# A change to a kernel

A Trainium2 kernel in raw Bass. Each change is traced through the code before it is run; then its result is given, and at the end why.

## The inputs

From the reference program:

~~~python
kernel_name = 'mk_conv_seq_d4_conv_nhwc96_r2_2deded'
~~~

The reference program's inputs, by name, type and shape:

~~~text
x: float32 [8, 64, 64, 48]
L0_conv_w_qkv: float32 [48, 144]
L0_conv_b_qkv: float32 [144]
L0_conv_w_ln: float32 [48, 48]
L0_conv_b_ln: float32 [48]
L0_conv_bn_gamma: float32 [48]
L0_conv_bn_beta: float32 [48]
L0_conv_bn_mean: float32 [48]
L0_conv_bn_var: float32 [48]
L0_conv_w1: float32 [1, 1, 96, 96]
L0_conv_b1: float32 [96]
L0_conv_w2: float32 [3, 3, 96, 96]
L0_conv_b2: float32 [96]
L0_conv_w3: float32 [1, 1, 96, 48]
L0_conv_b3: float32 [48]
L1_conv_dw_kernel: float32 [3, 3, 1, 48]
L1_conv_dw_bias: float32 [48]
L1_conv_pw_kernel: float32 [1, 1, 48, 48]
L1_conv_pw_bias: float32 [48]
L1_conv_gamma: float32 [48]
L1_conv_beta: float32 [48]
L1_conv_moving_mean: float32 [48]
L1_conv_moving_var: float32 [48]
L2_conv_Wr: float32 [48, 4]
L2_conv_br: float32 [4]
L2_conv_Wpw: float32 [4, 48, 192]
L2_conv_bpw: float32 [4, 192]
L2_conv_Wdw: float32 [4, 3, 3, 192]
L2_conv_bdw: float32 [4, 192]
L2_conv_Wpwl: float32 [4, 192, 48]
L2_conv_bpwl: float32 [4, 48]
L2_conv_g1: float32 [192]
L2_conv_b1: float32 [192]
L2_conv_m1: float32 [192]
L2_conv_v1: float32 [192]
L2_conv_g2: float32 [192]
L2_conv_b2: float32 [192]
L2_conv_m2: float32 [192]
L2_conv_v2: float32 [192]
L2_conv_g3: float32 [48]
L2_conv_b3: float32 [48]
L2_conv_m3: float32 [48]
L2_conv_v3: float32 [48]
L3_conv_dw_kernel: float32 [3, 3, 1, 48]
L3_conv_dw_bias: float32 [48]
L3_conv_pw_kernel: float32 [1, 1, 48, 48]
L3_conv_pw_bias: float32 [48]
L3_conv_gamma: float32 [48]
L3_conv_beta: float32 [48]
L3_conv_moving_mean: float32 [48]
L3_conv_moving_var: float32 [48]
~~~

## The kernel

This version passes the check below. Parts that the changes do not touch are left out, as marked.

~~~python
from contextlib import ExitStack
import concourse.bass as bass
from concourse import mybir
F32 = mybir.dt.float32
F32R = mybir.dt.float32r
ALU = mybir.AluOpType
ACT = mybir.ActivationFunctionType
AX = mybir.AxisListType
IMAGES, H, W, C = 8, 64, 64, 48
C2 = 2 * C
TOKENS = H * W
PAIRS = H // 2
HALF = TOKENS // 2
STEP = 2
RUN = PAIRS // STEP
EXPERTS = 4
M = 192
M1 = 128
M2 = M - M1
TAPS = 9
WP = W + 2
BANK = 512
CHUNKS = TOKENS // BANK
PCHUNKS = HALF // BANK
ROWS = BANK // W
Q_AT, X_AT, ONE_AT, K_AT, TOK = 0, C, 2 * C, 2 * C + 1, 3 * C + 1
ODD_AT = 64
P2 = ODD_AT + C
# ... lines 29 to 39 left out
U_ROWS = U_WDW + EXPERTS * TAPS
Y_DW, Y_DWB, Y_B1, Y_B3 = 0, 2 * TAPS, 2 * TAPS + 2, 2 * TAPS + 4
Y_ALL = Y_B3 + 1
E_BOTTOM, E_OTHER, E_ALL = M1, M1 + M2, M1 + 3 * M2
SPARE = ODD_AT - C
# ... lines 45 to 48 left out
X_LOADS, STORES = 3 * STEP, 2 * STEP
Y1_BUFFERS = 3
PIECES = 4
# ... lines 52 to 58 left out
        sem, each, nth = self.readers[k - 2]
# ... lines 60 to 66 left out
        self.sem, self.each = sem, each
    def begin(self, engine, image):
        self.engine, self.image, self.k = engine, image, 0
# ... lines 70 to 75 left out
def columns(ap, offset, dims):
    return bass.AP(ap.tensor, ap.offset + offset, [list(ap.ap[0])] + [list(d) for d in dims])
# ... lines 78 to 80 left out
def conv_chain_kernel(nc, a, out):
    ctx = ExitStack()
    with ctx:
        def sb(name, shape, dt=F32):
            return ctx.enter_context(nc.sbuf_tensor(name, shape, dt))
        def sem(name):
            return ctx.enter_context(nc.semaphore(name))
# ... lines 88 to 104 left out
        w2_h, w2_l = sb("w2_h", [128, TAPS, C2], F32R), sb("w2_l", [C2, TAPS, C2], F32R)
# ... lines 106 to 114 left out
        s1, s2, u, r = (sb(n, [128, k, 2 * RUN]) for n, k in (("s1", 2), ("s2", 1), ("u", 2), ("r", 1)))
# ... lines 116 to 120 left out
        dyn = sb("dyn", [128, Y_ALL])
        routed = sb("routed", [P2, M])
        wk, mean_b = routed[0:C2, :], routed[:, 0:128]
        ew_h, ew_l = (sb(n, [C2, E_ALL], F32R) for n in ("ew_h", "ew_l"))
        mixed = sb("mixed", [128, 2 * C])
        pk = mixed[:, :].rearrange("p (c f) -> p c f", c=2)
        prod = mixed[:, 0:Y_ALL * EXPERTS].rearrange("p (y e) -> p y e", e=EXPERTS)
        pc = sb("pc", [128, 3, C])
# ... lines 129 to 136 stand in the diff
        v = sb("v", [P2, 2, BANK])
        a_parts = {n: sb(f"a_parts{n}", [128, 2, PAIRS + 2, WP], F32R) for n in (L1, L3)}
        a_h, a_l = ({n: a_parts[n][0:P2, part, :, :] for n in (L1, L3)} for part in range(2))
        b_parts = y1_parts[:, :, 1:PAIRS + 1, :]
        x2 = [sb(f"x2_{name}", [C2, HALF], F32R) for name in ("even", "odd")]
        x2_h, x2_l = (y1_parts[0:P2, part, PAIRS + 1:H + 1, 1:W + 1] for part in range(2))
        h1a = sb("h1a", [128, H + 2, WP])
        h1b = sb("h1b", [128, PAIRS + 2, WP])
        dwa = sb("dwa", [128, H, W])
        dwb = sb("dwb", [128, PAIRS, W])
# ... lines 147 to 152 left out
        def scratch(partitions, width):
            at = scratch_used[0]
            scratch_used[0] += width
            assert scratch_used[0] <= (H + 2) * WP
            return h1a_flat[0:partitions, at:at + width]
# ... lines 158 to 167 left out
        w2_f, wt_f = scratch(128, TAPS * C2), scratch(P2, 6 * C2)
        w2_two_f, w2_one_f = scratch(128, 3 * C2), scratch(128, 3 * C2)
        col96, colm = scratch(P2, T_ROWS), scratch(128, 2 * U_ROWS).rearrange("p (c u) -> p c u", c=2)
        banks = [ctx.enter_context(nc.psum_tensor(f"bank{n}", [128, BANK], F32)) for n in range(8)]
# ... lines 172 to 185 left out
        xq_ready, y1_slope, y1_max, y1h_ready, y1l_ready, y1l_last = (
            sem(n) for n in ("xq_ready", "y1_slope", "y1_max", "y1h_ready", "y1l_ready", "y1l_last"))
# ... lines 188 to 191 left out
        tap1_ready, edge_cleared = sem("tap1_ready"), sem("edge_cleared")
        last_third_copied, thirds_copied = sem("last_third_copied"), [sem(f"thirds_copied{p}") for p in range(PIECES)]
        diag_ready, taps_done = sem("diag_ready"), sem("taps_done")
        h1b_ready, h1a_ready, h2_ready = (sem(n) for n in ("h1b_ready", "h1a_ready", "h2_ready"))
        v3_ready, ah3_ready, al3_ready = (sem(n) for n in ("v3_ready", "ah3_ready", "al3_ready"))
        sync_waits = sem("sync_waits")
        outc_ready, ot_ready, stored = sem("outc_ready"), sem("ot_ready"), sem("stored")
        attn_chain, attn2_chain = Chain(sem("attn_chain"), 5), Chain(sem("attn2_chain"), 2)
# ... lines 200 to 206 stand in the diff
                      + [(gt_ready, 2, 2), (w1_ready, 1, 1)]
                      + [(xq_ready, CHUNKS, n + 1) for n in range(CHUNKS)])
        B_W3, B_L1, B_RW, B_HALO, B_E = 0, (4, 5, 6, 7), 8, 9, 10
        ring_b = Ring(banks[2:4], [(v_ready, PCHUNKS, n + 1) for n in range(PCHUNKS)]
                      + [(x2_ready, PCHUNKS, n + 1) for n in range(PCHUNKS)]
                      + [(rwz_ready, 1, 1), (h1b_ready, 6, 2)]
                      + [(h1b_ready, 6, n + 3) for n in range(4)] + [(h1a_ready, 8, n + 1) for n in range(8)])
        C_1, C_2 = 0, 8
        ring_c = Ring(banks[4:6], [(y1_max, CHUNKS, n + 1) for n in range(CHUNKS)]
                      + [(y2_ready, CHUNKS, n + 1) for n in range(CHUNKS)])
        D_P, D_L3, D_OUT = 0, (4, 5, 7, 9), (6, 8, 10, 11)
        ring_d = Ring(banks[6:8], [(ah3_ready, PCHUNKS, n + 1) for n in range(PCHUNKS)]
                      + [(outc_ready, PCHUNKS, 1), (outc_ready, PCHUNKS, 2), (ot_ready, 4, 1), (outc_ready, PCHUNKS, 3),
                         (ot_ready, 4, 2), (outc_ready, PCHUNKS, 4), (ot_ready, 4, 3), (ot_ready, 4, 4)], first_free=True)
# ... lines 221 to 230 stand in the diff
                r0 = n * UNIT_ROWS
                return h1b, dwb[:, r0:r0 + UNIT_ROWS, :], 1, r0
            r0 = (n - OTHER_UNITS) * UNIT_ROWS
            return h1a, dwa[:, r0:r0 + UNIT_ROWS, :], 0, r0
# ... lines 235 to 250 stand in the diff
        tap_diag = tok[:, :, :, :].rearrange("p b i c -> p (b i c)")[:, 0:TAPS * 128]
        loads, first_loads = [], []
        def load(dst, src):
            loads.append((dst, src))
        def both(table, r0, rows, src):
            return columns(table[r0:r0 + rows, :], 0, [[ODD_AT, 2], [1, C]]), twice(src)
# ... lines 257 to 285 left out
        for par in range(2):
            half, apart = slice(par * C, (par + 1) * C), slice(par * ODD_AT, par * ODD_AT + C)
            for n, name in ((L1, "L1_conv_pw_kernel"), (L3, "L3_conv_pw_kernel")):
                load(columns(pw[n][apart, :], 0, [[ODD_AT, 2], [1, C]]), twice(a[name].rearrange("a b i o -> (a b i) o")))
            wpw_src = a["L2_conv_Wpw"].rearrange("e c m -> c e m")
            load(wpw[half, :, :], wpw_src)
# ... lines 292 to 301 left out
        for r0, rows, src in ((U_BPW, EXPERTS, a["L2_conv_bpw"]), (U_BDW, EXPERTS, a["L2_conv_bdw"]),
                              (U_WDW, EXPERTS * TAPS, a["L2_conv_Wdw"].rearrange("e h w m -> (e h w) m"))):
            load(tab192[r0:r0 + rows, :], src)
        cleared_tiles = [w1b, w2_one_f, tab96, w3p, pw[L1], pw[L3], wr]
        def y1_tokens(k):
            return y1[:, k % Y1_BUFFERS, :].rearrange("p (j w) -> p j w", w=W)
        def y1_view(tile, k):
            r0 = 1 + 2 * ROWS * (k // 2) + k % 2
            return tile[:, r0:r0 + 2 * ROWS - 1:2, 1:W + 1]
        def tokens(at, outer=()):
            return columns(tok[:, :, :, :], at, [*outer, [TOK, 2 * RUN], [1, C]])
        def token(par, i, at, n):
            return tok[:, par, i, at:at + n]
        def after(engine, semaphore, value):
            if not isinstance(value, int) or value > 0:
                engine.wait_ge(semaphore, value)
        marks = {}
        H1B_WRITES, H1A_WRITES = 6, 8
        POOL_CHUNKS = CHUNKS - 1
# ... lines 321 to 325 left out
        def _(dve):
# ... lines 327 to 346 left out
            def fold_norm(inv, shift, gamma, mean, beta):
                step(nc.vector.reciprocal(inv, inv))
                step(nc.vector.tensor_tensor(inv, inv, gamma, ALU.mult))
                step(nc.vector.tensor_tensor(shift, inv, mean, ALU.mult))
# ... lines 351 to 358 left out
            for at in (0, ODD_AT):
                step(nc.vector.tensor_scalar(bn_fold[:, at:at + C], ident[0:C + 1, 0:C], inv0[:, 0:1], None, ALU.mult))
            step(nc.vector.tensor_copy(bn_fold[:, P2:P2 + 1], ident[0:C + 1, C:C + 1]))
            step(nc.vector.tensor_copy(bn_fold[0:C, P2:P2 + 1], shift96[0:C, L0:L0 + 1]), "bn_fold")
            for at in (0, ODD_AT):
                step(nc.vector.tensor_copy(twin[at:at + C, :], ident[at:at + C, at:at + C]))
# ... lines 365 to 367 left out
            step(nc.vector.tensor_reduce(qk_mean[:, :], qk, axis=AX.X, op=ALU.add))
            step(nc.vector.tensor_scalar(qk_mean[:, :], qk_mean[:, :], -1.0 / C, None, ALU.mult))
            step(nc.vector.tensor_tensor(wqk[:, :].rearrange("p (s c) -> p s c", s=2), qk,
                                         columns(qk_mean[:, :], 0, [[1, 2], [0, C]]), ALU.add))
            for par in range(2):
                step(nc.vector.tensor_scalar(qkw[:, par * C2:(par + 1) * C2], wqk[:, :], mask_token[:, par:par + 1], None, ALU.mult))
# ... lines 374 to 377 left out
            step(nc.vector.tensor_tensor(p1b[:, C2:C2 + 1], banks[4][0:C, C:C + 1], col0[0:C, Z_BLN:Z_BLN + 1], ALU.add), "p1")
# ... lines 379 to 381 left out
            step(nc.vector.tensor_scalar(b2s[:, :], b2c[:, :], SLOPE, None, ALU.mult), "attention")
            def prepare_conv2():
                dve.wait_ge(w2_loaded, 16 * W2_LOADS)
                w2_src = w2_f.rearrange("p (t o) -> p t o", t=TAPS)
# ... lines 386 to 389 left out
                for tile, rows in ((y1_parts, H + 2), (a_parts[L1], PAIRS + 2), (a_parts[L3], PAIRS + 2)):
                    edge = tile[:, :, :, :].bitcast(F32)
                    step(nc.vector.memset(edge[:, :, 0:rows:rows - 1, :], 0.0))
# ... lines 393 to 399 left out
            def prepare_norms():
                dve.wait_ge(prep_pe, 10)
                step(nc.vector.tensor_copy(col96[:, :], banks[7][0:P2, 0:T_ROWS]))
                step(nc.vector.tensor_copy(colm[:, :, :], banks[6][:, 0:2 * 64].rearrange("p (c u) -> p c u", c=2)[:, :, 0:U_ROWS]), "columns")
                step(nc.vector.tensor_scalar_add(inv96[:, L1:], col96[:, T_VAR:T_VAR + 3], BN_EPS))
                step(nc.vector.tensor_scalar_add(invm[:, :, :], colm[:, :, U_VAR:U_VAR + 2], BN_EPS), "variances")
            def prepare_pairs():
# ... lines 407 to 409 left out
                step(nc.vector.tensor_scalar(norm1[:, 0:M1], ident[:, :], invm[:, 0, 0:1], None, ALU.mult))
                step(nc.vector.tensor_scalar(norm1[0:M2, M1:M], ident[0:M2, 0:M2], invm[0:M2, 1, 0:1], None, ALU.mult))
                step(nc.vector.tensor_scalar(norm3[:, :], ident[0:C, 0:C], inv96[0:C, L2:L2 + 1], None, ALU.mult))
                dve.wait_ge(prep_pe, 12)
                for n, (layer, s0, pwb) in enumerate(((L1, T_S1, T_PWB1), (L3, T_S3, T_PWB3))):
                    step(nc.vector.scalar_tensor_tensor(out=conv_bias[:, n:n + 1], in0=banks[7][0:P2, 64 + n:65 + n],
                                                        scalar=col96[:, pwb:pwb + 1], in1=inv96[:, layer:layer + 1],
                                                        op0=ALU.add, op1=ALU.mult))
                    step(nc.vector.tensor_tensor(conv_bias[:, n:n + 1], conv_bias[:, n:n + 1], shift96[:, layer:layer + 1], ALU.add))
                    step(nc.vector.tensor_tensor(wt_f.rearrange("p (k g o) -> p k g o", k=3, g=4),
                                                 columns(col96[:, :], s0, [[1, 3], [3, 4], [0, C]]),
                                                 columns(pw[layer][:, :], 0, [[0, 3], [0, 4], [1, C]]), ALU.mult))
                    own, beside = (wt_f.rearrange("p (k b g o) -> p k b g o", k=3, b=2, g=2)[:, :, b, :, :] for b in range(2))
                    for src, parts in ((own, [t[layer][0:P2, :, :] for t in (wt_h, wt_l)]),
                                       (beside, [t[:, :, :].bitcast(F32R) for t in wt_beside[layer]])):
                        hi, lo = (columns(t, 0, [[P2, 3], [ODD_AT, 2], [1, C]]) for t in parts)
# ... lines 426 to 428 left out
            def prepare_experts():
# ... lines 430 to 433 left out
                step(nc.vector.tensor_tensor(pick[:, ODD_AT:P2], ident[0:C2, 0:C], ident[0:C2, C:C2], ALU.add))
                dve.wait_ge(prep_pe, 15)
                step(nc.vector.tensor_tensor(wpw[:, :, :], wpw[:, :, :], columns(banks[7][0:C2, :], 192, [[0, EXPERTS], [1, M]]), ALU.mult))
                step(nc.vector.tensor_tensor(wpl[:, :, :, :].rearrange("p e c f -> p (e c) f"),
                                             wpl[:, :, :, :].rearrange("p e c f -> p (e c) f"),
                                             columns(banks[7][:, :], 128, [[0, 2 * EXPERTS], [1, C]]), ALU.mult))
                step(nc.vector.memset(mask_half[:, :], 0.0))
                for half in range(2):
                    step(nc.vector.memset(mask_half[half * M2:(half + 1) * M2, half:half + 1], 1.0))
                for c in range(2):
                    w_in = colm[:, c, U_WDW:U_ROWS].rearrange("p (e t) -> p t e", e=EXPERTS)
                    step(nc.vector.tensor_scalar(lin[:, Y_DW + c * TAPS:Y_DW + (c + 1) * TAPS, :], w_in,
                                                 invm[:, c, 1:2], None, ALU.mult))
                    step(nc.vector.tensor_scalar(lin[:, Y_DWB + c, :], colm[:, c, U_BDW:U_BDW + EXPERTS], invm[:, c, 1:2], None, ALU.mult))
                    step(nc.vector.tensor_scalar(lin[:, Y_B1 + c, :], colm[:, c, U_BPW:U_BPW + EXPERTS], invm[:, c, 0:1], None, ALU.mult))
                    step(nc.vector.tensor_copy(lin_const[:, Y_DWB + c:Y_DWB + c + 1], shiftm[:, c, 1:2]))
                    step(nc.vector.tensor_copy(lin_const[:, Y_B1 + c:Y_B1 + c + 1], shiftm[:, c, 0:1]))
                step(nc.vector.tensor_scalar(lin[0:P2, Y_B3, :], col96[:, T_BPWL:T_BPWL + EXPERTS], inv96[:, L2:L2 + 1], None, ALU.mult))
# ... lines 452 to 454 left out
            def norms_begin(image):
                attn_chain.begin(dve, image)
                dve.wait_ge(squared, 16 * image + 16)
                attn_chain(nc.vector.tensor_reduce(s1[:, :, :], tokens(Q_AT, [[K_AT - Q_AT, 2]]), axis=AX.X, op=ALU.add))
                attn_chain(nc.vector.tensor_scalar_add(s1[:, :, :], s1[:, :, :], 1e-7))
                nc.vector.reciprocal(u[:, :, :], s1[:, :, :]).then_inc(u_ready, 1)
                dve.wait_ge(q4_ready, image + 1)
                dve.wait_ge(u_ready, image + 1)
                attn_chain(nc.vector.tensor_reduce(s2[:, 0, :], q4.rearrange("p (n c) -> p n c", c=C), axis=AX.X, op=ALU.add))
                attn_chain(nc.vector.tensor_tensor(s2[:, 0, :], s2[:, 0, :], u[:, 0, :], ALU.mult))
                attn_chain(nc.vector.tensor_tensor(s2[:, 0, :], s2[:, 0, :], u[:, 0, :], ALU.mult))
                nc.vector.tensor_scalar_max(s2[:, 0, :], s2[:, 0, :], 1e-12).then_inc(norm_q, 1)
                attn_chain.end()
            def norms_end(image):
# ... lines 469 to 471 left out
                attn2_chain(nc.vector.tensor_tensor(r[:, 0, :], r[:, 0, :], u[:, 0, :], ALU.mult))
                q = tokens(Q_AT)
                nc.vector.tensor_tensor(q, q, columns(r[:, :, :], 0, [[1, 2 * RUN], [0, C]]), ALU.mult).then_inc(q_scaled, 1)
                attn2_chain.end()
            def sums_out(image):
                bank = ring_a.bank(A_G)
                dve.wait_ge(g_done, 2 * image + 2)
                for at in (0, ODD_AT):
                    nc.vector.tensor_copy(gs[at:at + C, :], bank[at:at + C, 0:SUMS]).then_inc(gs_ready, 1)
# ... lines 481 to 483 left out
                nc.vector.tensor_tensor(gm[:, :], both_parities, gram_mask[:, :], ALU.mult).then_inc(gt_ready, 1)
            def conv1_weights(image):
# ... lines 486 to 488 left out
                dve.wait_ge(root_k, image + 1)
                nc.vector.reciprocal(rk[:, :], rk[:, :]).then_inc(rk_ready, 1)
                dve.wait_ge(rk_ready, image + 1)
                nc.vector.tensor_scalar(w1_cur[0:C, :], bank[0:C, 0:C2], rk[:, 0:1], None, ALU.mult).then_inc(w1_ready, 1)
            def depthwise_at(image, place, steps=slice(None)):
# ... lines 494 to 515 stand in the diff
                bank = ring_b.bank(B_HALO)
                dve.wait_ge(expand_done, 13 * f + 1)
                for n, (half, r) in enumerate(((slice(0, M2), PAIRS + 1), (slice(M2, M1), 0))):
                    nc.vector.tensor_scalar(h1b[half, r, 1:W + 1], bank[half, n * W:(n + 1) * W],
                                            dyn[half, Y_B1 + 1:Y_B1 + 2], 0.0, ALU.add, ALU.max).then_inc(h1b_ready, 1)
            def h1b_rows(f, n):
                par, g = n % 2, n // 2
                r0 = 1 + 2 * ROWS * g + par
                dve.wait_ge(expand_done, 13 * f + n + 2)
                nc.vector.tensor_scalar(h1b[:, r0:r0 + 2 * ROWS - 1:2, 1:W + 1],
                                        ring_b.bank(B_E + n)[:, :].rearrange("p (j w) -> p j w", w=W),
                                        dyn[:, Y_B1 + 1:Y_B1 + 2], 0.0, ALU.add, ALU.max).then_inc(h1b_ready, 1)
            def conv1_out(image, f):
                if image is not None:
                    after(dve, l3_done, PCHUNKS * (image - 1))
                    after(dve, x2_copied, 16 * X2_COPIES * image)
# ... lines 532 to 534 left out
                for k in range(BEFORE, CHUNKS + 1):
# ... lines 536 to 541 left out
                    dve.wait_ge(y1_slope, CHUNKS * image + k)
                    bank, buffer = ring_c.bank(C_1 + k - 1)[0:C2, :], (k - 1) % Y1_BUFFERS
                    nc.vector.tensor_tensor(y1_view(y1_h, k - 1), bank.rearrange("p (j w) -> p j w", w=W), y1_tokens(k - 1), ALU.max).then_inc(y1h_ready, 1)
                    nc.vector.tensor_tensor(y1[:, buffer, :], bank, y1[:, buffer, :], ALU.max).then_inc(y1_max, 1)
                if image is not None:
                    dve.wait_ge(y1_max, CHUNKS * image + CHUNKS)
                    dve.wait_ge(y1h_ready, CHUNKS * image + CHUNKS)
                    nc.vector.tensor_tensor(y1_view(y1_l, CHUNKS - 1), y1_tokens(CHUNKS - 1),
                                            y1_view(y1_h, CHUNKS - 1).bitcast(F32), ALU.subtract).then_inc(y1l_last, 1)
            def conv2_out(f, back):
                for k in range(CHUNKS):
                    low = k // 2 - 1 if k >= 3 and k % 2 == 1 else None
                    if low is None:
                        depthwise_at(back, BY_CONV2 + k)
                    else:
                        depthwise_at(back, BY_CONV2 + k, steps=slice(0, 1))
                        l1_low_part(f, low)
                        depthwise_at(back, BY_CONV2 + k, steps=slice(1, None))
                    dve.wait_ge(y2_slope, CHUNKS * f + k + 1)
                    dst = y2[(k // 2) % 2][:, (k % 2) * BANK:(k % 2 + 1) * BANK]
                    nc.vector.scalar_tensor_tensor(out=dst, in0=ring_c.bank(C_2 + k)[0:C2, :],
                                                   scalar=b2c[:, 0:1], in1=dst,
                                                   op0=ALU.add, op1=ALU.max).then_inc(y2_ready, 1)
                    if k >= 2 and k % 2 == 0:
                        w3_out(f, k // 2 - 1)
            def w3_out(f, m):
# ... lines 568 to 570 left out
                nc.vector.scalar_tensor_tensor(
                    out=v[:, m % 2, :], in0=ring_b.bank(B_W3 + m)[0:P2, :], scalar=col0[:, Z_B3:Z_B3 + 1],
                    in1=xcm[0:P2, m * BANK:(m + 1) * BANK], op0=ALU.add, op1=ALU.add).then_inc(v_ready, 1)
# ... lines 574 to 576 left out
            def low_part(hi, lo, src, m):
                rows = slice(m * ROWS + 1, (m + 1) * ROWS + 1)
                return nc.vector.scalar_tensor_tensor(
                    out=lo[:, rows, 1:W + 1], in0=src[:, m % 2, :].rearrange("p (j w) -> p j w", w=W), scalar=0.0,
                    in1=hi[:, rows, 1:W + 1].bitcast(F32), op0=ALU.max, op1=ALU.subtract)
# ... lines 582 to 585 left out
            def x2_low_part(f, m):
                dve.wait_ge(x2h_ready, PCHUNKS * f + m + 1)
                rows = slice(m * ROWS, (m + 1) * ROWS)
                nc.vector.tensor_tensor(x2_l[:, rows, :], x2_m[:, m % 2, :].rearrange("p (j w) -> p j w", w=W),
                                        x2_h[:, rows, :].bitcast(F32), ALU.subtract).then_inc(x2l_ready, 1)
            def mean_out(f):
                dve.wait_ge(x2_ready, PCHUNKS * f + PCHUNKS)
                nc.vector.tensor_reduce(mean[:, :], msum[:, :], axis=AX.X, op=ALU.add).then_inc(mean_sum, 1)
                dve.wait_ge(mean_sum, f + 1)
                nc.vector.tensor_scalar(mean_b[:, :], ones[0:P2, :], mean[:, 0:1], 1.0 / TOKENS, ALU.mult, ALU.mult)\
                    .then_inc(mean_ready, 1)
            def route(f):
                dve.wait_ge(rw_done, f + 1)
                nc.vector.tensor_tensor(rwz[:, :], ring_b.bank(B_RW)[:, 0:EXPERTS], br[:, :], ALU.add).then_inc(rwz_ready, 1)
            def mix(chain, dst, src):
                chain(nc.vector.tensor_scalar(dst, src[:, 0, :], rw[0:dst.shape[0], 0:1], None, ALU.mult))
                for e in range(1, EXPERTS):
                    chain(nc.vector.scalar_tensor_tensor(out=dst, in0=src[:, e, :], scalar=rw[0:dst.shape[0], e:e + 1],
                                                         in1=dst, op0=ALU.mult, op1=ALU.add))
            def mix_weights(f):
                weight_chain.begin(dve, f)
                dve.wait_ge(rw_ready, f + 1)
                weight_chain(nc.vector.tensor_tensor(prod[:, :, :], lin[:, :, :], columns(rw[:, :], 0, [[0, Y_ALL], [1, EXPERTS]]), ALU.mult))
                weight_chain(nc.vector.tensor_reduce(dyn[:, :], prod[:, :, :], axis=AX.X, op=ALU.add))
                weight_chain(nc.vector.tensor_tensor(dyn[:, :], dyn[:, :], lin_const[:, :], ALU.add))
                mix(weight_chain, wk[:, :], wpw[:, :, :])
                parts = ((slice(0, M1), slice(0, M1)), (slice(E_OTHER, E_OTHER + M2), slice(M1, M)))
# ... lines 613 to 622 left out
                for half in range(2):
                    nc.vector.tensor_scalar(pc[:, 1 + half, :], pk[:, 1, :], mask_half[:, half:half + 1], None, ALU.mult)\
                        .then_inc(pc_ready, 1)
            def iteration(f, attn, back):
# ... lines 627 to 649 left out
                    norms_begin(attn)
                mix_weights(f)
                if attn is not None:
                    norms_end(attn)
                    sums_out(attn)
# ... lines 655 to 662 stand in the diff
            sums_out(0)
            conv1_weights(0)
            conv1_out(0, None)
            prepare_norms()
            prepare_pairs()
            iteration(0, 1, None)
            with dve.Fori(1, IMAGES - 1) as f:
                iteration(f, f + 1, f - 1)
            iteration(IMAGES - 1, None, IMAGES - 2)
            for m in range(PCHUNKS):
                l3_low_part(IMAGES - 1, m)
# ... lines 674 to 679 left out
        def load_x(sp, image):
            src = x_rows(image)
            wait(sp, xqt_done, CHUNKS * image)
            for at, of in ((X_AT, 0), (RUN * TOK + X_AT - ODD_AT, 0), (RUN * TOK + X_AT, 1)):
                for j in range(STEP):
                    dst = columns(tok[j * W:(j + 1) * W, :, :, :], at, [[TOK, RUN], [1, C]])
                    sp.dma_start(dst, src[of, j]).then_inc(x_loaded, 16)
        def copy_beside(sp, n, m):
            r0, rows = m * ROWS, ROWS
            rest = C - 2 * SPARE
            below, above = slice(r0 + 2, r0 + rows + 2), slice(r0, r0 + rows)
            here, behind = slice(r0, r0 + rows), slice(r0 + 1, r0 + rows + 1)
            own, dst = a_parts[n][:, :, :, :].bitcast(F32), b_parts.bitcast(F32)
            for to, frm in ((own[C:ODD_AT, :, behind, :], own[0:SPARE, :, below, :]),
                            (own[P2:128, :, behind, :], own[SPARE:2 * SPARE, :, below, :]),
                            (dst[0:rest, :, here, :], own[2 * SPARE:C, :, below, :]),
                            (dst[rest:APART, :, here, :], own[ODD_AT:P2, :, above, :])):
                to, frm = (t.rearrange("p a h w -> p a (h w)") for t in (to, frm))
                sp.dma_start(to, frm).then_inc(b_copied[n][m], 16)
            for to, frm in ((dst[APART:APART + rest, :, here, :], own[2 * SPARE:C, :, below, :]),
                            (dst[APART + rest:128, :, here, :], own[ODD_AT:P2, :, above, :])):
                to, frm = (t.rearrange("p a h w -> p a (h w)") for t in (to, frm))
                sp.dma_start(to[:, :, 1:], frm[:, :, :-1]).then_inc(b_copied[n][m], 16)
        def copy_thirds(sp, image):
            wait(sp, edge_cleared, image + 1)
            for p in range(PIECES):
                rows = slice(1 + p * H // PIECES, 1 + (p + 1) * H // PIECES)
                high, low = (y1_parts[:, part, rows, :].bitcast(F32).rearrange("p h w -> p (h w)") for part in range(2))
                wait(sp, y1l_ready, POOL_CHUNKS * image + min(2 * p + 2, POOL_CHUNKS))
# ... lines 709 to 714 left out
        def copy_x2(sp, f):
# ... lines 716 to 718 left out
            for par in range(2):
                for n, src in enumerate((x2_h, x2_l)):
                    sp.dma_start(x2[par][n * C:(n + 1) * C, :].bitcast(F32).rearrange("p (j w) -> p j w", w=W),
                                 src[par * ODD_AT:par * ODD_AT + C, :, :].bitcast(F32)).then_inc(x2_copied, 16)
        def store(sp, image):
            wait(sp, ot_ready, 4 * image + 4)
            dst = out[image].rearrange("(i j b) w c -> j b w i c", j=STEP, b=2)
            for j in range(STEP):
                src = ot[j * W:(j + 1) * W, :].rearrange("p (b i c) -> p b i c", b=2, c=C)
                for par in range(2):
                    sp.dma_start(dst[j, par], src[:, par]).then_inc(stored, 16)
        def beside_l1(sp, f):
            for m in range(PCHUNKS):
# ... lines 732 to 734 left out
                wait(sp, conv2_done, CHUNKS * f + m + 2)
# ... lines 736 to 744 left out
        def _(sp):
# ... lines 746 to 753 left out
            for tile, r0, src in ((w2_f, 0, w2_rows), (w2_f, C2, w2_rows[2 * THIRD:C2]),
                                  (w2_two_f, 0, w2_rows[0:2 * THIRD, 0:TAPS:3]), (w2_two_f, 2 * THIRD, w2_rows[THIRD:2 * THIRD, 1:TAPS:3]),
                                  (w2_two_f, C2, w2_rows[0:THIRD, 1:TAPS:3]), (w2_one_f, 0, w2_rows[0:2 * THIRD, 2:TAPS:3])):
# ... lines 757 to 763 left out
            for n in (L1, L3):
                for src, tile in zip(wt_beside[n], (wt_h[n], wt_l[n])):
                    dst = tile[:, :, :].bitcast(F32)
                    rest = C - 2 * SPARE
                    for to, frm in ((dst[C:ODD_AT, 0:3, :], src[0:SPARE, :, :]), (dst[P2:128, 0:3, :], src[SPARE:2 * SPARE, :, :]),
                                    (dst[0:rest, 3:5, :], src[2 * SPARE:C, 1:3, :]), (dst[rest:APART, 3:5, :], src[ODD_AT:P2, 1:3, :]),
                                    (dst[APART:APART + rest, 3, :], src[2 * SPARE:C, 0, :]),
                                    (dst[APART + rest:128, 3, :], src[ODD_AT:P2, 0, :])):
# ... lines 772 to 784 left out
            with sp.Fori(1, IMAGES - 1) as f:
                iteration(f, f + 1, f - 1)
            iteration(IMAGES - 1, None, IMAGES - 2)
            beside_l3(sp, IMAGES - 1, IMAGES)
            store(sp, IMAGES - 1)
            sp.wait_ge(stored, 16 * STORES * IMAGES)
        @block.gpsimd
        def _(pool):
# ... lines 793 to 799 left out
            def scale_k(image):
                pool.wait_ge(squared, 16 * image + 16)
                pool.wait_ge(u_ready, image + 1)
                k = tokens(K_AT)
                nc.gpsimd.tensor_tensor(k, k, columns(u[:, :, :], 2 * RUN, [[1, 2 * RUN], [0, C]]), ALU.mult).then_inc(k_scaled, 1)
            def split_y1(image):
                for k in range(POOL_CHUNKS):
                    pool.wait_ge(y1h_ready, CHUNKS * image + k + 1)
# ... lines 808 to 818 stand in the diff
            pe.wait_ge(masks_ready, 4)
            nc.tensor.matmul(banks[0][ODD_AT:P2, 0:Z_ROWS], tab0[:, :], ident[0:Z_ROWS, 0:Z_ROWS], start=True, stop=True)
            nc.tensor.matmul(banks[0][0:C, 0:Z_ROWS], tab0[:, :], ident[0:Z_ROWS, 0:Z_ROWS], start=True, stop=True).then_inc(prep_pe, 1)
            pe.wait_ge(prep_dve, marks["bn_fold"])
            nc.tensor.matmul(banks[2][0:P2 + 1, 0:3 * C], bn_fold[:, :], wqkv[:, :], start=True, stop=True).then_inc(prep_pe, 1)
            nc.tensor.matmul(banks[3][0:C, 0:C + 1], wqkv[:, 2 * C:3 * C], bn_fold[:, ODD_AT:], start=True, stop=True).then_inc(prep_pe, 1)
# ... lines 825 to 832 left out
            def prepare_columns():
# ... lines 834 to 836 left out
                for half in range(2):
                    nc.tensor.matmul(banks[6][half * M2:(half + 1) * M2, 64:64 + U_ROWS], tab192[:, M1:M],
                                     ident[0:U_ROWS, 0:U_ROWS], start=True, stop=True).then_inc(prep_pe, 1)
            def prepare_biases():
                pe.wait_ge(prep_dve, marks["columns"])
# ... lines 842 to 844 left out
            def transpose_x(image, chunks):
                for n in chunks:
# ... lines 847 to 849 left out
                    for m in range(4):
                        i = 4 * n + m
                        both_rows = columns(tok[:, :, :, :], (RUN + i) * TOK + X_AT - ODD_AT, [[1, P2]])
# ... lines 853 to 864 left out
            def attention_sums(image):
                bank = ring_a.take(pe, image, A_G)
                pe.wait_ge(k_scaled, image + 1)
                for i in range(RUN):
                    for par, at in enumerate((0, ODD_AT)):
                        last = nc.tensor.matmul(bank[at:at + C, 0:SUMS], token(par, i, K_AT, C), token(par, i, X_AT, SUMS),
# ... lines 871 to 881 left out
            def conv1(image, f):
                for k in range(BEFORE, CHUNKS + 1):
                    if image is not None and 0 <= k < CHUNKS:
# ... lines 885 to 892 left out
                    if image is not None and k > 0:
# ... lines 894 to 896 left out
                        pe.wait_ge(xq_ready, CHUNKS * image + k)
# ... lines 898 to 901 left out
            def conv2(image):
                pe.wait_ge(edge_cleared, image + 1)
                for k in range(CHUNKS):
                    bank = ring_c.take(pe, image, C_2 + k)
                    piece = min((k + 1) // 2, PIECES - 1)
                    def pixels(kh, kw):
                        return slice(k * ROWS + kh, k * ROWS + kh + ROWS), slice(kw, kw + W)
                    if k + 2 <= CHUNKS:
                        pe.wait_ge(y1h_ready, CHUNKS * image + k + 2)
                    for t in range(TAPS):
                        rows, cols = pixels(t // 3, t % 3)
                        nc.tensor.matmul(bank[0:C2, :], w2_l[:, t, :], y1_h[:, rows, cols], start=t == 0, stop=False)
                    if k % 2 == 1 or k == 0:
                        pe.wait_ge(last_third_copied, 16 * (PIECES * image + piece + 1))
                    for t in range(TAPS):
                        rows, cols = pixels(t // 3, t % 3)
                        nc.tensor.matmul(bank[0:C2, :], w2_h[:, t, :], y1_parts[:, 0, rows, cols], start=False, stop=False)
                    if k % 2 == 1 or k == 0:
                        pe.wait_ge(thirds_copied[piece], 32 * (image + 1))
                    for kh in range(3):
                        for wgt, kw in ((w2_two, 0), (w2_one, 2)):
                            rows, cols = pixels(kh, kw)
                            last = nc.tensor.matmul(bank[0:C2, :], wgt[:, kh, :], y1_parts[:, 1, rows, cols],
# ... lines 925 to 928 left out
            def w3(image, m):
                bank = ring_b.take(pe, image, B_W3 + m)
                pe.wait_ge(y2_ready, CHUNKS * image + 2 * m + 2)
                rows = y2[m % 2].rearrange("p (j b w) -> p j b w", b=2, w=W)
                for par in range(2):
                    last = nc.tensor.matmul(bank[par * ODD_AT:(par + 1) * ODD_AT, :], w3p[:, :], rows[:, :, par, :], start=True, stop=True)
                    last.then_inc(w3_done, 1)
            def pair_conv(image, layer, ring, places, done, chunks):
                for m in chunks:
                    bank = ring.take(pe, image, places[m])
                    pe.wait_ge(b_copied[layer][m], 16 * B_COPIES * (image + 1))
                    rows = slice(m * ROWS, (m + 1) * ROWS)
                    for n, (wgt, part) in enumerate(((wt_h, 0), (wt_l, 0), (wt_h, 1))):
                        own, beside = a_parts[layer][:, part, 1:PAIRS + 1, :], b_parts[:, part, :, :]
                        for kw in range(3):
                            nc.tensor.matmul(bank[0:P2, :], wgt[layer][:, kw, :], own[:, rows, kw:kw + W],
                                             start=n + kw == 0, stop=False)
                        nc.tensor.matmul(bank[0:P2, :], wgt[layer][:, 3, :], beside[:, rows, 1:W + 1], start=False, stop=False)
                        last = nc.tensor.matmul(bank[0:P2, :], wgt[layer][:, 4, :], beside[:, rows, 2:W + 2], start=False, stop=n == 2)
                    last.then_inc(done, 1)
# ... lines 949 to 952 left out
            def expand_rows(out_ap, at, par, rows, start, stop):
# ... lines 954 to 956 left out
            def expand_halo(image):
# ... lines 958 to 960 left out
                half = PAIRS // 2
                expand_rows(bank[:, 0:W], E_OTHER, 0, slice(half, half + 1), True, True)
                expand_rows(bank[:, W:2 * W], E_BOTTOM, 1, slice(half - 1, half), True, True).then_inc(expand_done, 1)
# ... lines 964 to 970 left out
            def last_taps(image):
                pe.wait_ge(diag_ready, TAPS)
                for n, b in enumerate(PE_BANKS):
                    pe.wait_ge(h1a_ready, H1A_WRITES * image + 2 * (((n + 1) * ROWS + 1) // (2 * ROWS) + 1))
# ... lines 975 to 979 left out
            def project(image, chunks, last_image=False):
                for m in chunks:
# ... lines 982 to 989 left out
                    pe.wait_ge(h2_ready, UNITS * image + finished)
                    first = dwa[:, :, :].rearrange("p (j b) w -> p j b w", b=2)[:, m * ROWS:(m + 1) * ROWS]
                    m2 = m % 2
                    other = dwb[:, :, :].rearrange("p (j b) w -> p j b w", b=2)[:, m2 * ROWS:(m2 + 1) * ROWS]
                    pixels = slice(m * BANK, (m + 1) * BANK)
# ... lines 995 to 1020 left out
            def iteration(f, attn, back):
# ... lines 1022 to 1027 left out
                else:
# ... lines 1029 to 1031 left out
                    for n in range(2):
                        rows, cols = slice(0, (M1, M2)[n]), slice(n * M1, (M1, M)[n])
                        nc.tensor.matmul(banks[7][0:C2, 192 + cols.start:192 + cols.stop], ones[rows, 0:C2], norm1[rows, cols],
# ... lines 1035 to 1069 left out
            with pe.Fori(1, IMAGES - 1) as f:
                iteration(f, f + 1, f - 1)
            iteration(IMAGES - 1, None, IMAGES - 2)
            last_taps(IMAGES - 1)
            project(IMAGES - 1, range(PCHUNKS), last_image=True)
            l3_and_out(IMAGES - 1)
            out_tokens(IMAGES - 1, (PCHUNKS - 1,))
        @block.scalar
        def _(act):
# ... lines 1079 to 1081 left out
            def x_out(image, chunks):
                for n in chunks:
                    act.wait_ge(xt_done, 4 * image + n + 1)
                    nc.scalar.activation(xcm[0:P2, n * BANK:(n + 1) * BANK], ring_a.bank(A_XT + n)[0:P2, :], ACT.Copy)\
                        .then_inc(xcm_ready, 1)
            def scores_out(image, groups):
                for n in groups:
                    act.wait_ge(qk_done, 8 * image + n + 1)
                    src = ring_a.bank(A_QK + n)[:, 0:4 * C2].rearrange("p (m b s c) -> p m b s c", m=2, b=2, s=2)
                    for s, at in enumerate((Q_AT, K_AT)):
                        dst = columns(tok[:, :, :, :], 2 * n * TOK + at, [[TOK, 2], [RUN * TOK, 2], [1, C]])
# ... lines 1093 to 1102 left out
            def conv1_slope(image, f):
                for k in range(BEFORE, CHUNKS + 1):
                    if image is not None and 0 <= k < CHUNKS:
                        act.wait_ge(xqt_done, CHUNKS * image + k + 1)
                        if k >= 2:
                            act.wait_ge(conv1_done, CHUNKS * image + k - 1)
                        nc.scalar.activation(xq[0:C2, k % 2, :], ring_a.bank(A_XQ + k)[0:C2, :], ACT.Copy).then_inc(xq_ready, 1)
                    if image is not None and k > 0:
                        act.wait_ge(conv1_done, CHUNKS * image + k)
                        if k > Y1_BUFFERS:
                            act.wait_ge(y1l_ready, POOL_CHUNKS * image + k - Y1_BUFFERS)
                        else:
                            after(act, y1l_last, image)
                        nc.scalar.activation(y1[:, (k - 1) % Y1_BUFFERS, :], ring_c.bank(C_1 + k - 1)[0:C2, :], ACT.Copy, scale=SLOPE)\
                            .then_inc(y1_slope, 1)
                    for n in expand_beside[k] if f is not None else ():
                        if n >= 4:
                            h1a_rows(f, n)
            def first_tap(image, n):
                _, dst, c, _ = unit(n)
                if n == PE_UNITS[0]:
# ... lines 1124 to 1132 stand in the diff
                    first_tap(back, 2)
                    first_tap(back, 3)
                for k in range(CHUNKS):
                    act.wait_ge(conv2_done, CHUNKS * f + k + 1)
                    after(act, w3_done, 2 * (PCHUNKS * f + k // 2 - 1))
                    if k == 2:
                        act.wait_ge(y1l_ready, POOL_CHUNKS * (f + 1))
                        act.wait_ge(y1l_last, f + 1)
                    nc.scalar.activation(y2[(k // 2) % 2][:, (k % 2) * BANK:(k % 2 + 1) * BANK],
                                         ring_c.bank(C_2 + k)[0:C2, :], ACT.Identity, bias=b2s[:, 0:1], scale=SLOPE)\
                        .then_inc(y2_slope, 1)
# ... lines 1144 to 1150 stand in the diff
            def l1_high_part(f, m):
                act.wait_ge(v_ready, PCHUNKS * f + m + 1)
                high_part(a_h[L1], v, m).then_inc(ah1_ready, 1)
            def high_part(hi, src, m):
                return nc.scalar.activation(hi[:, m * ROWS + 1:(m + 1) * ROWS + 1, 1:W + 1],
                                            src[:, m % 2, :].rearrange("p (j w) -> p j w", w=W), ACT.Relu)
            def project_affine(b, l1_images, m):
# ... lines 1158 to 1162 left out
                src, bias = ring_d.bank(D_P + m)[0:P2, :], dyn[0:P2, Y_B3:Y_B3 + 1]
                nc.scalar.activation(v[:, m % 2, :], src, ACT.Relu, bias=bias).then_inc(v3_ready, 1)
                nc.scalar.activation(a_h[L3][:, m * ROWS + 1:(m + 1) * ROWS + 1, 1:W + 1],
                                     src.rearrange("p (j w) -> p j w", w=W), ACT.Relu, bias=bias).then_inc(ah3_ready, 1)
            def l1_out(f, chunks):
                for m in chunks:
# ... lines 1169 to 1171 left out
                    nc.scalar.activation(x2_m[:, m % 2, :], ring_b.bank(B_L1[m])[0:P2, :], ACT.Identity,
# ... lines 1173 to 1175 left out
                    nc.scalar.activation(x2_h[:, m * ROWS:(m + 1) * ROWS, :], x2_m[:, m % 2, :].rearrange("p (j w) -> p j w", w=W), ACT.Copy)\
# ... lines 1177 to 1180 left out
            def l3_out(b, chunks):
                for m in chunks:
                    act.wait_ge(l3_done, PCHUNKS * b + m + 1)
                    nc.scalar.activation(outc[:, m * BANK:(m + 1) * BANK], ring_d.bank(D_L3[m])[0:P2, :], ACT.Identity,
# ... lines 1185 to 1189 left out
            def tokens_out(b, chunks):
                for n in chunks:
                    act.wait_ge(outt_done, 4 * b + n + 1)
                    src = columns(ring_d.bank(D_OUT[n])[:, :], 0, [[ODD_AT, 2], [P2, 4], [1, C]])
                    dst = columns(ot, 4 * n * C, [[RUN * C, 2], [C, 4], [1, C]])
                    nc.scalar.activation(dst, src, ACT.Copy).then_inc(ot_ready, 1)
            def h1a_rows(f, n):
                par, g = n % 2, (n - 4) // 2
                r0 = 1 + 2 * ROWS * g + par
                act.wait_ge(expand_done, 13 * f + n + 2)
                nc.scalar.activation(h1a[:, r0:r0 + 2 * ROWS - 1:2, 1:W + 1],
                                     ring_b.bank(B_E + n)[:, :].rearrange("p (j w) -> p j w", w=W), ACT.Relu,
                                     bias=dyn[:, Y_B1:Y_B1 + 1]).then_inc(h1a_ready, 1)
            def iteration(f, attn, back):
# ... lines 1204 to 1219 left out
                if back is not None:
                    finish_unit(back, 4)
                    finish_unit(back, 5)
# ... lines 1223 to 1243 left out
                for t in range(TAPS) if attn is None else ():
                    nc.scalar.activation(tap_diag[:, t * 128:(t + 1) * 128], ident[:, :], ACT.Copy,
                                         scale=dyn[:, Y_DW + t:Y_DW + t + 1]).then_inc(diag_ready, 1)
# ... lines 1247 to 1257 left out
            iteration(0, 1, None)
            with act.Fori(1, IMAGES - 1) as f:
                iteration(f, f + 1, f - 1)
            iteration(IMAGES - 1, None, IMAGES - 2)
            act.wait_ge(h1a_ready, H1A_WRITES * IMAGES)
# ... lines 1263 to 1275 stand in the diff
            l3_and_tokens_out(IMAGES - 1, range(1, PCHUNKS))
            tokens_out(IMAGES - 1, (PCHUNKS - 1,))
def kernel(**inputs):
    import numpy as _np
    import concourse.bacc as _bacc
    from concourse import mybir as _mybir
# ... lines 1282 to 1288 left out
    out = nc.dram_tensor("out_dram", (IMAGES, H, W, C), _mybir.dt.float32, kind="ExternalOutput").ap()
    conv_chain_kernel(nc, args, out)
    return _run(nc, [arrays], core_ids=[0]).results[0]["out_dram"]
~~~

## The check

Each version is built for the chip and then run in the instruction-level simulator with its race detector on. The run must end, and the outputs must be finite and agree with the reference within bounds. A version can fail by a data race, a semaphore race, a deadlock, NaN or inf, wrong values, a read of memory that it has not written, or a refusal by the build. The simulator fills memory that was never written with NaN and refuses most reads of bytes that still belong to an earlier tile.

## Change 1, to the kernel above

~~~diff
--- before.py
+++ after.py
@@ -129,8 +129,8 @@
         tok = sb("tok", [128, 2, RUN, TOK])
         xcm = sb("xcm", [P2 + 1, RUN * 128])
         xq = sb("xq", [C2 + 1, 2, BANK])
-        y1_buffers = sb("y1", [P2, Y1_BUFFERS, BANK])
-        y1, x2_m = y1_buffers[0:C2, :, :], y1_buffers[:, 0:2, :]
+        y1_buffers = sb("y1", [128, Y1_BUFFERS, BANK])
+        y1, x2_m = y1_buffers[0:C2, :, :], y1_buffers[0:P2, 0:2, :]
         y1_parts = sb("y1_parts", [128, 2, H + 2, WP], F32R)
         y1_h, y1_l = (y1_parts[0:C2, part, :, :] for part in range(2))
         y2 = [t[0:C2, 0:2, :].rearrange("p a n -> p (a n)") for t in (xq, y1)]
@@ -200,7 +200,7 @@
         weight_chain = Chain(sem("weight_chain"), 11)
         rk_ready, mean_sum, pc_ready = sem("rk_ready"), sem("mean_sum"), sem("pc_ready")
         project_weight_chain = Chain(sem("project_weight_chain"), 4)
-        tap_step = sem("tap_step")
+        tap_step, pool_tap, pool_times = sem("tap_step"), sem("pool_tap"), sem("pool_times")
         A_XT, A_QK, A_G, A_M2, A_XQ = 0, 4, 12, 13, 14
         ring_a = Ring(banks[0:2], [(xcm_ready, 4, n + 1) for n in range(4)]
                       + [(squared, 16, 2 * n + 2) for n in range(8)]
@@ -221,10 +221,15 @@
         UNIT_ROWS = 2 * ROWS
         OTHER_UNITS = PAIRS // UNIT_ROWS
         UNITS = OTHER_UNITS + H // UNIT_ROWS
-        FIRST_STEPS, PAIR_STEPS = 2 * TAPS, 2 * (TAPS - 1)
-        TAP_STEPS = FIRST_STEPS + (UNITS - 2) // 2 * PAIR_STEPS
+        POOL_UNIT, POOL_TAPS = 1, 2 * TAPS
+        pool_product = y1_buffers[:, Y1_BUFFERS - 1, :].rearrange("p (j w) -> p j w", w=W)
+        def in_turn(*units):
+            return [(n, t) for t in range(TAPS) for n in units if t > 0 or n < OTHER_UNITS]
+        STEPS = in_turn(0, 2) + in_turn(3, 4) + in_turn(5)
+        LAST_STEPS = in_turn(0, 4) + in_turn(5)
+        TAP_STEPS = len(STEPS)
         BY_CONV1, BY_CONV2, BY_PROJECT = 0, CHUNKS, 2 * CHUNKS
-        steps_at = (0,) * CHUNKS + (7, 4, 4, 4, 4, 4, 4, 4) + (1, 1, 6, 7)
+        steps_at = (0,) * CHUNKS + (6, 4, 4, 4, 4, 3, 4, 4) + (1, 1, 3, 3)
         assert sum(steps_at) == TAP_STEPS
         def unit(n):
             if n < OTHER_UNITS:
@@ -235,16 +240,8 @@
         def tap_input(n, t):
             src, _, _, r0 = unit(n)
             return src[:, r0 + t // 3:r0 + t // 3 + UNIT_ROWS, t % 3:t % 3 + W]
-        def tap_of_step(s):
-            if s < FIRST_STEPS:
-                return s % 2, s // 2
-            pair, rest = divmod(s - FIRST_STEPS, PAIR_STEPS)
-            return 2 + 2 * pair + rest % 2, 1 + rest // 2
-        def last_step(n):
-            return FIRST_STEPS + n // 2 * PAIR_STEPS - 1 + n % 2
-        def finished_at(place):
-            done = sum(steps_at[:place])
-            return [n for n in range(UNITS) if done < last_step(n) <= done + steps_at[place]]
+        def last_step(n, order=STEPS):
+            return order.index((n, TAPS - 1)) + 1
         PE_UNITS = (2, 3)
         PE_CHUNKS = len(PE_UNITS) * UNIT_ROWS * W // BANK
         PE_BANKS = (0, 1, 4, 5)
@@ -494,22 +491,23 @@
                 if image is not None:
                     done = sum(steps_at[:place])
                     chosen = range(done, done + steps_at[place])[steps]
-                    depthwise(image, chosen.start, chosen.stop)
-            def depthwise(image, s0, s1, skipped=0):
-                for s in range(s0, s1):
-                    n, t = tap_of_step(s)
+                    depthwise(image, STEPS, chosen, 1)
+            def depthwise(image, order, chosen, first_of_act):
+                for s in chosen:
+                    n, t = order[s]
                     _, dst, c, _ = unit(n)
                     weight = dyn[:, Y_DW + c * TAPS + t:Y_DW + c * TAPS + t + 1]
                     if s == 0:
                         after(dve, stored, 16 * STORES * image)
                         dve.wait_ge(h1b_ready, H1B_WRITES * (image + 1))
                     if n >= 2 and t == 1:
-                        dve.wait_ge(tap1_ready, (UNITS - 2) * image + n - 1 - (len(PE_UNITS) if skipped else 0))
+                        dve.wait_ge(tap1_ready, (UNITS - 2) * image + n - first_of_act)
                     if t == 0:
                         nc.vector.tensor_scalar(dst, tap_input(n, 0), weight, dyn[:, Y_DWB + c:Y_DWB + c + 1],
                                                 ALU.mult, ALU.add).then_inc(tap_step, 1)
                     else:
-                        dve.wait_ge(tap_step, TAP_STEPS * image + s - 1 - skipped)
+                        if (n, t - 1) in order:
+                            dve.wait_ge(tap_step, TAP_STEPS * image + order.index((n, t - 1)) + 1)
                         nc.vector.scalar_tensor_tensor(out=dst, in0=tap_input(n, t), scalar=weight,
                                                        in1=dst, op0=ALU.mult, op1=ALU.add).then_inc(tap_step, 1)
             def halo_out(f):
@@ -655,8 +653,7 @@
                     conv1_weights(attn)
                 conv1_out(attn, f)
                 if attn is None:
-                    depthwise(f, 0, FIRST_STEPS)
-                    depthwise(f, FIRST_STEPS + PAIR_STEPS, TAP_STEPS, skipped=PAIR_STEPS)
+                    depthwise(f, LAST_STEPS, range(len(LAST_STEPS)), 1 + len(PE_UNITS))
             prepare_conv2()
             norms_begin(0)
             norms_end(0)
@@ -808,11 +805,32 @@
                     pool.wait_ge(y1_max, CHUNKS * image + k + 1)
                     nc.gpsimd.tensor_tensor(y1_view(y1_l, k), y1_tokens(k), y1_view(y1_h, k).bitcast(F32),
                                             ALU.subtract).then_inc(y1l_ready, 1)
+            def unit_taps(image):
+                _, dst, c, _ = unit(POOL_UNIT)
+                after(pool, stored, 16 * STORES * image)
+                pool.wait_ge(h1b_ready, H1B_WRITES * (image + 1))
+                def everywhere(at):
+                    return columns(dyn[:, :], at, [[0, ROWS], [0, W]])
+                for t in range(TAPS):
+                    for half in range(2):
+                        rows, done = slice(half * ROWS, (half + 1) * ROWS), 2 * t + half
+                        if done > 0:
+                            pool.wait_ge(pool_tap, POOL_TAPS * image + done)
+                        nc.gpsimd.tensor_tensor(pool_product, tap_input(POOL_UNIT, t)[:, rows, :], everywhere(Y_DW + c * TAPS + t),
+                                                ALU.mult).then_inc(pool_times, 1)
+                        pool.wait_ge(pool_times, POOL_TAPS * image + done + 1)
+                        sum_so_far = dst[:, rows, :] if t > 0 else everywhere(Y_DWB + c)
+                        nc.gpsimd.tensor_tensor(dst[:, rows, :], sum_so_far, pool_product, ALU.add).then_inc(pool_tap, 1)
             scale_k(0)
             split_y1(0)
-            with pool.Fori(1, IMAGES) as image:
+            scale_k(1)
+            split_y1(1)
+            with pool.Fori(2, IMAGES) as image:
+                unit_taps(image - 2)
                 scale_k(image)
                 split_y1(image)
+            unit_taps(IMAGES - 2)
+            unit_taps(IMAGES - 1)
         @block.tensor
         def _(pe):
             pe.wait_ge(norm_loaded, 16 * NORM_LOADS)
@@ -1124,9 +1142,12 @@
                     act.wait_ge(h1a_ready, H1A_WRITES * (image + 1))
                 nc.scalar.activation(dst, tap_input(n, 0), ACT.Identity, bias=dyn[:, Y_DWB + c:Y_DWB + c + 1],
                                      scale=dyn[:, Y_DW + c * TAPS:Y_DW + c * TAPS + 1]).then_inc(tap1_ready, 1)
-            def finish_unit(image, n, skipped=0):
+            def finish_unit(image, n, order=STEPS):
                 _, dst, _, _ = unit(n)
-                act.wait_ge(tap_step, TAP_STEPS * image + last_step(n) - skipped)
+                if n == POOL_UNIT:
+                    act.wait_ge(pool_tap, POOL_TAPS * (image + 1))
+                else:
+                    act.wait_ge(tap_step, TAP_STEPS * image + last_step(n, order))
                 nc.scalar.activation(dst, dst, ACT.Relu).then_inc(h2_ready, 1)
             def conv2_slope(f, back):
                 if back is not None:
@@ -1144,7 +1165,7 @@
                     if back is not None:
                         for n in {2: (4,), 3: (5,)}.get(k, ()):
                             first_tap(back, n)
-                        for n in finished_at(BY_CONV2 + k):
+                        for n in {5: (0, 1), 6: (2,), 7: (3,)}.get(k, ()):
                             finish_unit(back, n)
                     if k >= 2 and k % 2 == 0:
                         l1_high_part(f, k // 2 - 1)
@@ -1263,13 +1284,13 @@
             for n in range(OTHER_UNITS + len(PE_UNITS), UNITS):
                 first_tap(IMAGES - 1, n)
             for n in range(OTHER_UNITS):
-                finish_unit(IMAGES - 1, n)
+                finish_unit(IMAGES - 1, n, LAST_STEPS)
             for n, b in enumerate(PE_BANKS):
                 act.wait_ge(taps_done, n + 1)
                 nc.scalar.activation(dwa[:, n * ROWS:(n + 1) * ROWS, :], banks[b][:, :].rearrange("p (j w) -> p j w", w=W),
                                      ACT.Relu, bias=dyn[:, Y_DWB:Y_DWB + 1]).then_inc(h2_ready, 1)
             for n in range(OTHER_UNITS + len(PE_UNITS), UNITS):
-                finish_unit(IMAGES - 1, n, skipped=PAIR_STEPS)
+                finish_unit(IMAGES - 1, n, LAST_STEPS)
             for m in range(PCHUNKS):
                 project_affine(IMAGES - 1, IMAGES, m)
             l3_out(IMAGES - 1, (0,))
~~~

### Trace

1. Hunks in order.
 - `y1_buffers` grows from P2 = 112 to 128 partitions, and `x2_m` is cut back to `[0:P2, 0:2]`.
 - Two semaphores are new: `pool_tap`, `pool_times`.
 - `POOL_UNIT = 1`, `pool_product` (buffer 2 of `y1_buffers`), `STEPS`, `LAST_STEPS` and `steps_at` replace the old step arithmetic. `tap_of_step` and `finished_at` go.
 - `depthwise` takes an order and a range; its `tap_step` wait names the previous tap of the same unit.
 - The tail `depthwise` is one call over `LAST_STEPS`.
 - Pool gains `unit_taps`, and its loop starts at 2.
 - ACT's `finish_unit` waits `pool_tap` for unit 1; finish places become a fixed table.

2. Sizes. ROWS = 512/64 = 8, UNIT_ROWS = 16, OTHER_UNITS = 2, UNITS = 6. `in_turn(0, 2)` gives 9+8 = 17, `in_turn(3, 4)` 16, `in_turn(5)` 8, so TAP_STEPS = 41. `steps_at` is 6+4+4+4+4+3+4+4 = 33, plus 1+1+3+3 = 8, making 41, so the assert holds. The wider tensor adds no bytes per partition: the free size is unchanged, and rows are reserved on all partitions.

3. Order by hand: (0,0)=0, (0,1)=1, (2,1)=2, ..., (0,8)=15, (2,8)=16, (3,1)=17, (4,1)=18, ..., (3,8)=31, (4,8)=32, (5,1)=33, ..., (5,8)=40. Does each accumulation see its predecessor? (0,1) waits 41*image+1, (2,2) at index 4 waits 3. For (n,1) with n>=2, (n,0) is not in the order, so only `tap1_ready` guards: 4*image + n - 1 gives 1, 2, 3, 4 for units 2 to 5. ACT's `first_tap` order is 2, 3, then 4 at k=2, 5 at k=3. The counts match.

4. Can the earlier use of unit 2 block? Step 2 now falls at DVE's k=0. ACT issues `first_tap(back, 2)` and `(back, 3)` before its k loop, ahead of `conv2_done`. Step 18 falls at k=4 and needs unit 4's first tap, which ACT issues at k=2 before `l1_high_part(f, 0)`. Unit 5 is needed only in the project places. No cycle forms.

5. ACT finishing: k=5 does units 0 and 1 (unit 0 needs 16, issued by k=3), k=6 unit 2 (needs 17, end of k=3), k=7 unit 3 (needs 32). DVE at k=7 runs step 29, then `l1_low_part(f, 2)`, then 30 to 32, then waits `y2_slope` for k=7. ACT increments `y2_slope` before `finish_unit(3)`, and `l1_high_part(f, 2)` came at k=6, so both sides move. Units 4 and 5 wait 33 and 41. `h2_ready` still counts units in order 0 to 5.

6. Pool operands: tap rows reach 16+2+16 = 34 = PAIRS+2, the end of `h1b`. Product and dst are [128, 8, 64]; `everywhere` broadcasts `dyn` with zero steps, as `scale_k` already does. Everything is SBUF, so the Trainium skill's rule that GpSimd cannot touch PSUM is met. Weight index Y_DW+9+t and bias Y_DWB+1 are those of c=1. Each half's product is written before it is read; partitions 96 to 127 of buffer 2 are thus never read raw.

7. Ordering inside `unit_taps`: the add waits `pool_times` at 18*image+done+1, the next mult waits `pool_tap` at 18*image+done. First trip: mult with no wait, wait 1, add; then wait `pool_tap` 1. Last: done = 17, ending at 18. Product RAW and WAR and the dst chain are closed by semaphores.

8. Does buffer 2 collide with y1 chunks 2 and 5? `unit_taps(image-2)` follows `split_y1(image-1)`, whose chunk-5 and chunk-6 steps waited `y1h_ready` and `y1_max`, so DVE's accesses are done. Pool's own chunk-5 read comes earlier on the same queue. The skill says each Q7 core runs its own 16 partitions and goes on to the next instruction only after its share; the rewrite touches the same partitions on the same core, so the read precedes it. `y2` and `x2_m` use buffers 0 and 1 only.

9. The opposite direction: ACT first writes buffer 2 for image f+1 in `conv1_slope` behind `conv1_done` and `y1l_last`. Is `unit_taps(f-1)` over by then? ACT's `finish_unit(back, 1)` at k=5 waits `pool_tap` 18*f. The printed DVE body ends with `conv1_out(attn, f)`; additionally conv1 of f+1 needs `w1_ready`, which descends from `k_scaled`, issued by Pool after `unit_taps(f-1)`. That closes it by a second route.

10. `dyn` is rewritten by `mix_weights(f)` while Pool may read image f-1's. DVE no longer does unit 1. `mix_weights` waits `rw_ready`, which descends through routing from `x2_ready`, hence from L1 convolution of all chunks. L1's high parts for m=2 come at ACT's k=6, after the k=5 wait on `pool_tap`. So all Pool reads are finished. `h1b` is rewritten with biases from that new `dyn`, hence later still.

11. `dwb` reuse: `after(pool, stored, 16 * STORES * image)` is the wait DVE uses; those stores follow projection of the previous image. ACT's Relu on unit 1 follows all 18 adds. A later store cannot satisfy the wait early, since it needs unit 1 finished.

12. Could Pool starve k scaling? `unit_taps(f-1)` needs `stored` for f-2 and `h1b_ready` 6*f; the latter comes from `conv1_out(f, f-1)`, which needs no Pool work later than `split_y1(f)`, already issued. DVE step 0 waits the same two values in conv2 of f, ahead of `norms_begin(f+1)`. `scale_k(f+1)` is needed only later. At f=0 Pool has already issued `scale_k(1)` and `split_y1(1)`.

13. Tail: `LAST_STEPS` is 17+8 = 25. `tap1_ready` waits are 28+4-3 = 29 and 30, with ACT's `first_tap` of 4 and 5 issued before any finish. Finish values are 16, 17, 25 above 287; `pool_tap` 144 comes from `unit_taps(7)`, which needs `stored` 448, as DVE does. Between `unit_taps(6)` and `(7)` that same wait orders the product reuse.

14. The SP iteration, the act iteration and the line computing `finished` are partly left out; the verdict does not lean on them. The riskiest access is Pool's `dyn` read, closed by `act.wait_ge(pool_tap, POOL_TAPS * (image + 1))` ahead of routing. No fault was found, so a pass is the forecast.

Verdict before the run: it passes the check (chance of passing: 88 in 100).

### Result

The version failed with a data race.

~~~text
RaceCondition: Single-core race (core 0)
WRITE(y1) without proper synchronization with prior op READ(y1) which is Pool instruction #24, but this WRITE is only synchronized with Pool instructions through #22.
Prior Instruction I-1947 :  PL TensorTensor wait:S[y1_max]>=14 out=[dt.float32r@y1_parts_set+6601:[[8712, 96], [132, 8], [1, 64]]] in=[dt.float32@y1_set+1024:[[1536, 96], [1, 512]], dt.float32@y1_parts_set+2245:[[8712, 96], [132, 8], [1, 64]]] op=AluOpType.subtract  update:S[y1l_ready]++1
Current Instruction I-1966 :  PL TensorTensor wait:S[h1b_ready]>=R[Pool_tmp_1963] out=[dt.float32@y1_set+1024:[[1536, 128], [1, 512]]] in=[dt.float32@h1b_set+1056:[[2244, 128], [66, 8], [1, 64]], dt.float32@dyn_set+9:[[23, 128], [0, 8], [0, 64]]] op=AluOpType.mult  update:S[pool_times]++1
~~~

## Trying a fix

Step 8 names this access pair and wrongly lets Pool queue order close it. The prior READ, #24, waits `y1_max` 14, so it is chunk 5 of image 1; the WRITE is the first `pool_product` multiply. `split_y1` must end by waiting for its own `y1l_ready` count.

~~~diff
--- before.py
+++ after.py
@@ -806,4 +806,5 @@
                     nc.gpsimd.tensor_tensor(y1_view(y1_l, k), y1_tokens(k), y1_view(y1_h, k).bitcast(F32),
                                             ALU.subtract).then_inc(y1l_ready, 1)
+                pool.wait_ge(y1l_ready, POOL_CHUNKS * (image + 1))
             def unit_taps(image):
                 _, dst, c, _ = unit(POOL_UNIT)
~~~

After `split_y1(image)` exactly 7 * (image + 1) increments of `y1l_ready` have been issued, all by Pool, so the wait is reachable and covers chunks 5 and 6 before any product write. A wait inside `unit_taps` on image + 2 would ask for 63 in the last call, more than the 56 that exist. ACT's later buffer writes follow `pool_tap`. The remaining risk is a second race in the new Pool work on `dwb`, `h1b` or `dyn`, partly behind left-out lines. Chance of passing: 85 in 100.

The patched version passed the check.

The run confirms that a wait on Pool's own `y1l_ready` count ends the report; the patched version was not run on a chip. The patch supplies the missing order and keeps the whole change. It gives the race detector the wait that it asks for; by the one-core argument below, it removes no fault that a chip would meet. It orders slightly more than the buffer needs: chunk 6 reads buffer 0, and after `split_y1(0)` the wait holds `scale_k(1)`, though no product write comes before `split_y1(1)` has waited too.

## Why change 1 failed

The rule, from the message, is that a Pool write to bytes that an earlier Pool instruction reads needs a wait, direct or through other engines, that covers that read's completion, or an explicit drain. Queue order does not count.

On a chip, not run, only the checker objects. Both instructions start at partition 0, so one Q7 core serves any shared partition, and the Trainium skill's GPSIMD page has a core start the next instruction only after finishing its share.

In the kernel before change 1, no printed Pool line wrote y1; ACT rewrote it behind `y1l_ready` and `y1l_last` waits.

The trace in hindsight. Step 8 found the right pair and closed it with "the rewrite touches the same partitions on the same core, so the read precedes it". That argument holds for the silicon by the skill page, but it was taken to satisfy a race detector that wants a wait or an explicit drain.

The printed code showed the demand. `unit_taps` itself waits `pool_times` before each add and `pool_tap` before each later multiply, although all of them are Pool instructions on the same partitions from start 0. Only the first multiply, left out by `if done > 0`, lacks such a wait. Of what precedes it, the `y1_max` wait for 15 in chunk 6 leads back through ACT's slope at k = 7 to `y1l_ready` 7 + 7 - 3 = 11, which is chunks 0 to 3 of image 1. Chunk 5 is left uncovered.

Step 7 noted "First trip: mult with no wait" and asked only about the chains of the product and `dst` inside `unit_taps`, not about the earlier y1 reads of the same buffer. The 41 steps, the `tap1_ready` values and the tail's 16, 17 and 25 hold. Step 14's "No fault was found" falls with step 8, and so does its choice of the `dyn` read as the riskiest access. The patched version puts the missing wait at the end of `split_y1`.

To carry over. When new Pool work reuses a buffer that earlier Pool instructions read, find for its first write a wait that covers the last such read's completion, or an explicit drain. Same core and same queue may satisfy the chip but not this race detector.
